# A change to a kernel

A Trainium2 kernel in raw Bass. Each change is traced through the code before it is run; then its result is given, and at the end why.

## The inputs

From the reference program:

~~~python
kernel_name = 'mk_gps_d1_gnn_r8_a2d5f0'
~~~

The reference program's inputs, by name, type and shape:

~~~text
x: float32 [1250, 512]
src: int32 [20000]
dst: int32 [20000]
L0_gnn_W1: float32 [512, 512]
L0_gnn_b1: float32 [512]
L0_gnn_W2: float32 [512, 512]
L0_gnn_b2: float32 [512]
L0_mix_Wq: float32 [512, 512]
L0_mix_Wk: float32 [512, 512]
L0_mix_Wv: float32 [512, 512]
L0_mix_W1: float32 [512, 512]
L0_mix_W2: float32 [512, 512]
L0_ffn_gate_weight: float32 [1, 512, 8]
L0_ffn_experts: float32 [8, 512, 512]
~~~

## The kernel

This version passes the check below. Parts that the changes do not touch are left out, as marked.

~~~python
from contextlib import ExitStack
import numpy as np
import concourse.bass as bass
from concourse import mybir
ALU = mybir.AluOpType
ACT = mybir.ActivationFunctionType
F32 = mybir.dt.float32
F32R = mybir.dt.float32r
BF16 = mybir.dt.bfloat16
F16 = mybir.dt.float16
I32 = mybir.dt.int32
I16 = mybir.dt.int16
U32 = mybir.dt.uint32
I8 = mybir.dt.int8
AX = mybir.AxisListType.X
N, D, E = 1250, 512, 20000
NE, TOPK = 8, 1250 // 8
TT = 125
NT = N // TT
C = D // 128
ET = 125
NE_T = E // ET
W = 17
VISITS = [20, 10, 8, 7] + [6] * 3 + [5] * 5 + [4] * 17 + [3] * 45
NB = len(VISITS)
NV = sum(VISITS)
SIDE = 3
NG = -(-NB // SIDE)
HOTW = SIDE * W * NT
# ... lines 30 to 36 stand in the diff
LN_EPS, CLIP_EPS, SINKHORN = 1e-5, 1e-6, 8
SLOT = TOPK // 2
NS = NE * 2
RING = 6
RADIX = 3
SHIFTS = list(range(27, -1, -RADIX))
WAYS = 2 ** RADIX
HALF = NT // 2
TP = NE_T // 2
EARLY = 2
CUTS = (slice(0, 112), slice(112, TT))
SPLIT_AT = {2: (("w2", 0),), 3: (("w2", 1),), 4: (("w2", 2),), 5: (("w2", 3),), 6: (("w1", 0), ("w1", 1)),
            7: (("w1", 2),), 8: (("w1", 3),)}
KB = 1024
def psum_plan():
    uses, filled, readers, turn = {}, [0] * 8, [[] for _ in range(8)], {}
    def use(name, banks, *read_by):
        k = turn.get(banks, 0)
# ... lines 55 to 57 left out
        filled[b] += 1
        readers[b] = list(read_by)
    low, high = (0, 1, 2, 3), (4, 5, 6, 7)
    def turned(i):
        if i < NT:
            use(f"xt{i}", high, ("xth_ready", i + 1), ("xtl_ready", i + 1))
    turned(0)
    turned(1)
    for i in range(NT):
        use(f"k{i}", low, ("k_stored", i + 1), ("kmax_step", i + 1))
        turned(i + 2)
    for c in range(C):
# ... lines 70 to 76 stand in the diff
    use("ranks", (5,), ("sel_ready", 1))
    use("homes", (6,), ("home_ready", 1))
    use("keys", (5,), ("place_key", 1))
    for c in range(C):
        use(f"vp{c}", (6, 7), ("vph_ready", c + 1), ("vpl_ready", c + 1))
        if c == 0:
            use("ks", (5,), ("krs_ready", 1))
    for c in range(C):
        use(f"cp{c}", low, ("cph_ready", c + 1), ("cpl_ready", c + 1))
    for b in (4, 5):
        uses[f"adj{b}"] = (b, None, readers[b])
        readers[b] = [("adj_hi", NG)]
# ... lines 89 to 122 left out
def block_columns():
    edges = [min(W * b, N) for b in range(NB + 1)]
# ... lines 125 to 134 left out
    return edges, column
# ... lines 136 to 164 left out
def gps_block(nc, x_in, src_t, dst_t, rows_in, gW1T, gb1, gW2T, gb2, WqT, WkT, Wv, mW1, mW2T,
# ... lines 166 to 168 left out
    with ExitStack() as ctx:
        base = nc.sbuf_base + (-nc.sbuf_base) % 32
        def at(name, shape, dt, off):
# ... lines 172 to 174 left out
        def small(name, shape, dt, area):
# ... lines 176 to 179 left out
            return at(name, shape, dt, off / KB)
        def sem(name):
            return ctx.enter_context(nc.semaphore(name))
        def pair(name, shape, off, step=8):
            return at(name + "H", shape, F32R, off), at(name + "L", shape, F32R, off + step)
        X = at("X", [128, NT, D], F32, 0)
# ... lines 186 to 189 left out
        XF = at("XF", [128, NT, D], F32, 100)
        K = at("K", [128, NT, D], F32, 100)
        AT = at("AT", [128, NT, N], F32R, 60)
        TH, TL = pair("T", [128, C, D], 109)
        QTH, QTL = pair("QT", [128, 2, C, 128], 109, 4)
        Q = at("Q", [128, 3, D], F32, 117)
        bias = [at("bias1", [128, D], F32, 123), at("bias2", [128, D], F32, 119)]
        W1H, W1L = pair("W1", [128, C, D], 125)
        VPH, VPL = pair("VP", [128, C, D], 125)
        AL = at("AL", [128, NT, N], I8, 125)
# ... lines 200 to 205 left out
        WKH, WKL = pair("WK", [128, C, D], 173)
        EH, EL = pair("E", [128, 4, D], 173)
        CPH, CPL = pair("CP", [128, C, D], 141)
        diag = at("diag", [128, C, 128], F32, 173)
        RAW_K = at("RAW_K", [128, C, D], F32, 157)
        RAW_2 = at("RAW_2", [128, C, D], F32, 165)
        RAW_A = at("RAW_A", [128, C, D], F32, 189)
        RAW_G2 = at("RAW_G2", [128, C, D], F32, 109)
        ZH = at("ZH", [128, C, N], F32R, 137.25)
        ZL = at("ZL", [128, C, N], F32R, 173)
        AC = at("AC", [128, 2, N - CHUNKS[2][0]], F32R, 192.75)
        Y = at("Y", [128, NT, D], F32, 137.25)
        YT = at("YT", [128, 2, C, TT + 3], F32, 157.5)
        YX = at("YX", [128, RING, 2, D], F32, 137.25)
        FTH = at("FTH", [128, 2, C, SLOT + 2], F32R, 125)
        FTL = at("FTL", [128, 2, C, SLOT + 2], F32R, 128)
        FO = at("FO", [128, 4, D], F32, 100)
        experts_at = [pair(f"WE{e}", [128, C, D], o) for e, o in enumerate((109, 173, 20, 36, 52, 68, 84, 0))]
        WEH, WEL = [p[0] for p in experts_at], [p[1] for p in experts_at]
        RAW_E = [at(f"RAW_E{e}", [128, C, D], F32, o + 8) for e, o in enumerate((109, 173, 20, 36, 52, 68, 84, 0))]
        KMAX = small("KMAX", [128, D], F32, "k")
        ROWS = small("ROWS", [128, 2, 2, ET], I32, "k")
        touch = small("touch", [128, 2, NB], F32, "k")
        below = small("below", [128, NB], F32, "k")
        EDGE = at("EDGE", [128, 2, NE_T], I32, 121)
        KEYS = at("KEYS", [128, 2, NE_T], F32, 117)
        SEL = small("SEL", [128, 2, NV], F16, "p")
# ... lines 233 to 235 left out
        ESUM = small("ESUM", [128, D], F32, "p")
        ident = small("ident", [128, 128], F32, "a")
# ... lines 238 to 243 left out
        keys = at("keys", [128, 3, 2, ET], F16, areas["a"][0] / KB)
        HOT_S = small("HOT_S", [128, RING_A, 128], BF16, "a")
        edge = at("edge", [128, 2, 2, ET], F32, areas["a"][0] / KB)
        HOT_D = small("HOT_D", [128, RING_A * W * NT], BF16, "a")
        RING_S = at("RING_S", [128, RING_B, 128], BF16, 125)
        RING_D = at("RING_D", [128, RING_B, W * NT], BF16, 129)
# ... lines 250 to 252 left out
        grp = small("grp", [128, 2, 2], F32, "a")
# ... lines 254 to 260 left out
        kmt = small("kmt", [128, C], F32, "a")
# ... lines 262 to 277 left out
        before = small("before", [128, NE, NT + 1], BF16, "c")
# ... lines 279 to 296 left out
        MASK = small("MASK", [128, NT, NE, WAYS], BF16, "m")
        THR = small("THR", [128, NE, WAYS], I32, "m")
        MET = small("MET", [128, NE, WAYS], F32, "m")
        RS = small("RS", [128, NT, SLOT], BF16, "m")
        PLACE = small("PLACE", [128, 2, NE, NT], F16, "m")
        GATE = small("GATE", [128, 3, 2, NE, NT], BF16, "m")
        PS = [ctx.enter_context(nc.psum_tensor(f"ps{b}", [128, 512], F32)) for b in range(8)]
        def view(name, chunks=C):
            return PS[plan[name][0]].rearrange("p (c t) -> p c t", c=chunks)
# ... lines 306 to 308 left out
        loads = {n: sem(f"ld_{n}") for n in ("edges", "w1", "w2", "wq", "wv", "b1", "b2", "g1",
                                             "g2", "gate", "pairs", *(f"exp{e}" for e in range(NE)))}
        done = {n: sem(n) for n in (
            "consts rconsts ranges eps_ready w_hi w_lo_dve w_lo_pool exp_hi el_split dve_chain pool_chain var_ready sqrt_ready inv_ready xf_ready xnh_ready "
            "xnl_ready xth_ready xtl_ready grp_ready touched sel_ready home_ready place_key mph_ready mpl_ready "
            "k_stored kmax_step diag_ready rmax_ready q_exp q_ready k_shift k_exp eh_ready el_ready "
            "esum_step krs_ready e_used vph_ready vpl_ready th_ready tl_ready cph_ready "
            "cpl_ready zero_ready keys_ready again_chain marked visited adj_hi q_inv qth_ready qtl_ready mix_added flag_in "
            "flag_ready again_full again_read zh_ready zl_ready ac_ready ac_used h1_biased h1h_ready h1l_ready h2_biased h2h_ready h2l_ready "
            "x_final var2_ready sqrt2_ready inv2_ready y_ready yt_ready yt_used p_ready ind_ready "
            "count_read rank_in tie_ready order_in place_ready route_ready idx_ready gate_in gate_ready st_scratch "
            "st_out fth_ready ftl_ready fo_ready").split()}
        gathered = [sem(f"gathered{r}") for r in range(RING)]
        scattered = [sem(f"scattered{s}") for s in range(4)]
        again = [sem(f"again{s}") for s in range(AGAIN)]
        again_used = [sem(f"again_used{s}") for s in range(AGAIN)]
        splits = {"wk": (RAW_K, WKH, WKL), "w2": (RAW_2, W2H, W2L), "w1": (RAW_A, W1H, W1L),
# ... lines 326 to 332 stand in the diff
        def lo_of(name, c):
            if (name, c) in by_dve:
                return done["w_lo_dve"], by_dve.index((name, c)) + 1
            return done["w_lo_pool"], by_pool.index((name, c)) + 1
        def reads(eng, name):
            eng.wait_ge(full[plan[name][0]], plan[name][1])
        def hot_s(v):
            r = ring_slot(v)
            return HOT_S[0:ET, r, :] if r < RING_A else RING_S[0:ET, r - RING_A, :]
        def hot_d(v, w):
            r = ring_slot(v)
# ... lines 344 to 356 left out
        def _(sp):
# ... lines 358 to 361 left out
            def load_x(i, n=1):
                for p in CUTS:
                    sp.dma_start(X[p, i:i + n, :], tiles(x_in, i, n)[p]).then_inc(ld_x[i], 16)
            def load_weight(name, w):
                sp.dma_start(splits[name][0][:], rows(w)).then_inc(loads[name], 16)
            load_x(0)
            load_x(1)
            for c in range(C):
                sp.dma_start(RAW_K[:, c, :], WkT[128 * c:128 * (c + 1), :]).then_inc(ld_wk[c], 16)
            for i in range(2, NT, 2):
                load_x(i, 2)
# ... lines 373 to 378 stand in the diff
                load_weight(name, w)
            sp.wait_ge(done["cpl_ready"], C)
            sp.dma_start(bias[0][0:TT, :], gb1.rearrange("(a f) -> a f", a=1).broadcast_to([TT, D])).then_inc(loads["b1"], 16)
            sp.wait_ge(done["mix_added"], NT)
            load_weight("g2", gW2T)
            sp.dma_start(EDGE[0:ET, 0, :], src_t).then_inc(loads["pairs"], 16)
            sp.dma_start(EDGE[0:ET, 1, :], dst_t).then_inc(loads["pairs"], 16)
            sp.dma_start(bias[1][0:TT, :], gb2.rearrange("(a f) -> a f", a=1).broadcast_to([TT, D])).then_inc(loads["b2"], 16)
            def store_x(i):
                sp.wait_ge(done["x_final"], i + 1)
                for p in CUTS:
                    sp.dma_start(tiles(out, i)[p], X[p, i:i + 1, :]).then_inc(done["st_out"], 16)
                    sp.dma_start(tiles(scratch, i)[p, :, D:2 * D], X[p, i:i + 1, :]).then_inc(done["st_scratch"], 16)
            def store_y(i):
                sp.wait_ge(done["y_ready"], i + 1)
                for p in CUTS:
                    sp.dma_start(tiles(scratch, i)[p, :, 0:D], Y[p, i:i + 1, :]).then_inc(done["st_scratch"], 16)
            def load_expert(e):
                sp.dma_start(RAW_E[e][:], rows(experts[e])).then_inc(loads[f"exp{e}"], 16)
            reads(sp, f"h2_{NT - 1}")
            sp.wait_ge(done["h2_biased"], NT)
            sp.wait_ge(done["zl_ready"], 3 * C)
            sp.dma_start(gw[:], rows(gate_w[0])).then_inc(loads["gate"], 16)
# ... lines 402 to 406 left out
            reads(sp, f"o{NT - 1}")
            for e in range(EARLY, NE - 1):
                load_expert(e)
            sp.wait_ge(done["st_out"], 16 * len(CUTS) * NT)
            sp.wait_ge(done["st_scratch"], 2 * 16 * len(CUTS) * NT)
            load_expert(NE - 1)
            for s in range(4):
                sp.wait_ge(scattered[s], 16 * (NS // 4))
        @block.gpsimd
        def _(pool):
            count = [0]
            def link(ins):
                count[0] += 1
                ins.then_inc(done["pool_chain"], 1)
                pool.wait_ge(done["pool_chain"], count[0])
            link(nc.gpsimd.memset(ones[:], 1.0))
            link(nc.gpsimd.affine_select(out=ident[:], in_=ones[:], pattern=[[-1, 128]], compare_op=ALU.is_equal,
                                         fill=0.0, base=0, channel_multiplier=1))
            link(nc.gpsimd.affine_select(out=tri[:], in_=ones[:], pattern=[[1, 128]], compare_op=ALU.is_gt,
                                         fill=0.0, base=0, channel_multiplier=-1))
            link(nc.gpsimd.iota(iota[:], [[1, 128]], base=0, channel_multiplier=0,
                                allow_small_or_imprecise_dtypes=True))
            link(nc.gpsimd.iota(start[:], [[W, NB + 1]], base=0, channel_multiplier=0,
                                allow_small_or_imprecise_dtypes=True))
            nc.gpsimd.iota(places[:], [[1, HOTW]], base=1, channel_multiplier=0,
                           allow_small_or_imprecise_dtypes=True).then_inc(done["consts"], 1)
            def split_lo(name, c):
                raw, hi, lo = splits[name]
# ... lines 435 to 450 stand in the diff
            reads(pool, f"mp{C - 1}")
            link(nc.gpsimd.memset(first[:, 0:VISITS[0]], 0.0))
            for s in range(VISITS[1]):
                n = sum(s < x for x in VISITS[1:])
                o = COLUMN[1, s]
                ins = nc.gpsimd.iota(first[:, o:o + n], [[W * NT, n]], base=W * NT, channel_multiplier=0,
                                     allow_small_or_imprecise_dtypes=True)
                if s + 1 < VISITS[1]:
                    link(ins)
            ins.then_inc(done["ranges"], 1)
            for c in range(C):
                split_lo("g2", c)
# ... lines 463 to 492 left out
        def _(pe):
            def opens(name):
                for what, value in plan[name][2]:
                    pe.wait_ge(done[what], value)
                return PS[plan[name][0]]
            def closes(name, ins):
                ins.then_inc(full[plan[name][0]], 1)
            def visits(unit, n):
                for v in VISITS_AT.get((unit, n), ()):
                    b, s = ORDER[v]
                    g = b // SIDE
                    if s == 0 and b % SIDE == 0:
                        if g < 2:
                            opens(f"adj{4 + g}")
# ... lines 507 to 512 left out
            def terms(ps, stationary, moving, first=True, last=True, between=None, at=1, before=None, unit=None, base=0):
                pairs = [(a, b, c) for c in range(C) for a, b in ((0, 0), (0, 1), (1, 0))]
                for n, (a, b, c) in enumerate(pairs):
                    if n == at and between is not None:
                        between()
# ... lines 518 to 521 left out
                    mm = pe.matmul(ps, stationary[a](c), moving[b](c), start=(first and n == 0), stop=(last and n == len(pairs) - 1))
                return mm
            def product(name, ps, stationary, moving, **kw):
                closes(name, terms(ps, stationary, moving, **kw))
# ... lines 526 to 531 left out
            def tile_product(name, i, wh, wl, **kw):
                product(name, opens(name)[0:TT, :], (tile_of(XTH, i), tile_of(XTL, i)), (rows_of(wh), rows_of(wl)), **kw)
            pe.wait_ge(done["zero_ready"], 1)
            for _ in range(WARM):
                pe.matmul(PS[plan["k0"][0]][:, 0:500], HOT_D[:, 0:128], HOT_D[:, 500:1000], start=True, stop=True)
            pe.wait_ge(done["consts"], 1)
            def turn_x(i):
                pe.wait_ge(done["xf_ready"], i + 1)
                opens(f"xt{i}")
                ps = view(f"xt{i}")
                for c in range(C):
                    mm = pe.transpose(ps[:, c, 0:TT], XF[0:TT, i, 128 * c:128 * (c + 1)], ident[0:TT, 0:TT])
                closes(f"xt{i}", mm)
            def wk_ready(c):
                pe.wait_ge(*lo_of("wk", c))
            turn_x(0)
            turn_x(1)
            for i in range(NT):
                pe.wait_ge(done["xtl_ready"], i + 1)
# ... lines 551 to 557 stand in the diff
                    turn_x(i + 2)
            def peak_rows():
# ... lines 560 to 579 stand in the diff
                for h in range(2):
                    pe.matmul(ps, tri[0:TP, 0:TP], touch[0:TP, h:h + 1, :].broadcast_to([TP, 2, NB]), start=(h == 0), stop=False,
                              skip_group_check=True)
                closes("ranks", pe.matmul(ps[:, 1, :], ident[0:TP, 0:TP], touch[0:TP, 0, :], start=False, stop=True,
                                          skip_group_check=True))
            def chosen_tiles():
                pe.wait_ge(done["sel_ready"], 1)
                pe.wait_ge(done["keys_ready"], 1)
                ps = opens("homes")[0:ET, 0:NV]
                for h in range(2):
                    mm = pe.matmul(ps, keys[0:TP, 0, h, :], SEL[0:TP, h, :], start=(h == 0), stop=(h == 1))
                closes("homes", mm)
                ps = opens("keys")[0:ET, 0:NV]
                for h in range(2):
                    for n in (1, 2):
                        mm = pe.matmul(ps, keys[0:TP, n, h, :], SEL[0:TP, h, :], start=(h == 0 and n == 1), stop=(h == 1 and n == 2))
                closes("keys", mm)
            def context(i):
                pe.wait_ge(done["el_ready"], i + 1)
                for c in range(C):
                    ps = opens(f"tt{c}") if i == 0 else PS[plan[f"tt{c}"][0]]
                    f = slice(128 * c, 128 * (c + 1))
                    for n, (x, e) in enumerate(((XNH, EH), (XNH, EL), (XNL, EH))):
                        mm = pe.matmul(ps[:], x[0:TT, i, f], e[0:TT, i % 4, :], start=(i == 0 and n == 0),
                                       stop=(i == NT - 1 and n == 2))
                    if i == NT - 1:
                        closes(f"tt{c}", mm)
                    elif c == C - 1:
                        mm.then_inc(done["e_used"], 1)
# ... lines 609 to 614 left out
            pe.wait_ge(*lo_of("wv", C - 1))
            for c in range(C):
                product(f"vp{c}", opens(f"vp{c}")[:], (block_of(WVH, c), block_of(WVL, c)), (rows_of(MPH), rows_of(MPL)),
                        unit=f"vp{c}")
                if c == 0:
                    pe.wait_ge(done["esum_step"], NT)
                    ps = opens("ks")
                    for f in range(C):
                        mm = pe.matmul(ps[:, f:f + 1], ESUM[0:TT, 128 * f:128 * (f + 1)], ones[0:TT, 0:1], start=True, stop=True)
                    closes("ks", mm)
            def turn_q(i):
                pe.wait_ge(done["q_ready"], i + 1)
                opens(f"qt{i}")
                for c in range(C):
                    mm = pe.transpose(view(f"qt{i}")[:, c, 0:TT], Q[0:TT, i % 3, 128 * c:128 * (c + 1)], ident[0:TT, 0:TT])
                closes(f"qt{i}", mm)
            def mix(i):
                ps = opens(f"xq{i}")[0:TT, :]
# ... lines 633 to 643 left out
            for c in range(C):
                product(f"cp{c}", opens(f"cp{c}")[:], (block_of(TH, c), block_of(TL, c)), (rows_of(VPH), rows_of(VPL)),
                        before=vp_ready if c == 0 else None, unit=f"cp{c}")
            pe.wait_ge(*lo_of("wq", C - 1))
            for i in range(NT):
                tile_product(f"q{i}", i, WQH, WQL, unit=f"q{i}")
# ... lines 650 to 654 left out
            pe.wait_ge(*lo_of("g1", C - 1))
            for i in range(NT):
                tile_product(f"h{i}", i, G1H, G1L, unit=f"h{i}")
# ... lines 658 to 677 left out
            for ch, (c0, c1) in enumerate(CHUNKS):
# ... lines 679 to 687 left out
                for f in range(C):
                    opens(f"z{ch}_{f}")
                    if ch == 0 and f == 0:
                        pe.wait_ge(done["adj_hi"], NG)
                    if ch == 0 and f == 2:
                        pe.wait_ge(done["flag_in"], 1)
                        flag_ps = opens("flag")[0:1, 0:1]
                        pe.matmul(flag_ps, many[0:TT, 1:2], ones[0:TT, 0:1], start=True, stop=False)
                        closes("flag", pe.matmul(flag_ps, over[0:TP, 0:1], ones[0:TP, 0:1], start=False, stop=True))
# ... lines 697 to 701 left out
                with pe.If(large[0] > 0):
# ... lines 703 to 706 left out
                    for k in range(NT):
                        pe.wait_ge(done["ac_ready"], ch * NT + k + 1)
                        for f in range(C):
                            for h in (H1H, H1L):
                                mm = pe.matmul(place(f), h[0:TT, k, 128 * f:128 * (f + 1)], AC[0:TT, k % 2, 0:c1 - c0], start=False, stop=False)
                        mm.then_inc(done["ac_used"], 1)
                with pe.Else():
                    pe.nop()
                for f in range(C):
                    k = NT - 1
                    pe.matmul(place(f), H1H[0:TT, k, 128 * f:128 * (f + 1)], AT[0:TT, k, c0:c1], start=False, stop=False)
                    closes(f"z{ch}_{f}", pe.matmul(place(f), H1L[0:TT, k, 128 * f:128 * (f + 1)], AT[0:TT, k, c0:c1], start=False, stop=True))
            pe.wait_ge(*lo_of("g2", C - 1))
            for i in range(NT):
                span = min(ch for ch, (_, c1) in enumerate(CHUNKS) if c1 >= TT * (i + 1))
                pe.wait_ge(done["zl_ready"], (span + 1) * C)
                product(f"h2_{i}", opens(f"h2_{i}")[0:TT, :], (block_of(ZH, i, TT), block_of(ZL, i, TT)), (rows_of(G2H), rows_of(G2L)))
            def turn_y(i):
                pe.wait_ge(done["y_ready"], i + 1)
                opens(f"yt{i}")
                for c in range(C):
                    mm = pe.transpose(view(f"yt{i}")[:, c, 0:TT], Y[0:TT, i, 128 * c:128 * (c + 1)], ident[0:TT, 0:TT])
                closes(f"yt{i}", mm)
            def logits(i):
                pe.wait_ge(done["yt_ready"], i + 1)
                for c in range(C):
                    mm = pe.matmul(PS[plan["logits"][0]][0:TT, NE * i:NE * (i + 1)], YT[:, i % 2, c, 0:TT], gw[:, c, :],
                                   start=(c == 0), stop=(c == C - 1))
                if i == NT - 1:
                    closes("logits", mm)
                else:
                    mm.then_inc(done["yt_used"], 1)
            def collect(i):
                ps = opens(f"o{i}")[0:TT, :]
# ... lines 741 to 748 left out
                with pe.If(large[0] > 0):
                    for k in range(NT):
                        pe.wait_ge(done["ac_ready"], (3 + i) * NT + k + 1)
                        for h in (H2H, H2L):
                            mm = pe.matmul(ps, AC[0:TT, k % 2, 0:TT], h[0:TT, k, :], start=False, stop=False)
                        mm.then_inc(done["ac_used"], 1)
# ... lines 755 to 757 left out
                closes(f"o{i}", pe.matmul(ps, AT[0:TT, NT - 1, t], H2L[0:TT, NT - 1, :], start=False, stop=True))
# ... lines 759 to 761 left out
            for i in range(NT + 2):
# ... lines 763 to 770 left out
                if i == 2:
                    opens("logits")
                    pe.wait_ge(loads["gate"], 16)
                if i >= 2:
                    logits(i - 2)
            for r in range(SINKHORN):
                pe.wait_ge(done["p_ready"], r + 1)
                closes(f"sink{r}", pe.matmul(opens(f"sink{r}")[0:TT, 0:NE], ones[0:TT, 0:TT], s8[0:TT, 0, :],
# ... lines 779 to 781 left out
            for r in range(len(SHIFTS)):
                ps = opens(f"rad{r}")
                for h in range(2):
                    pe.wait_ge(done["ind_ready"], 2 * r + h + 1)
                    for i in range(HALF * h, HALF * (h + 1)):
                        mm = pe.matmul(ps[0:TT, 0:NE * WAYS], ones16[0:TT, 0:TT], MASK[0:TT, i].rearrange("p e c -> p (e c)"),
                                       start=(i == 0), stop=(i == NT - 1))
                closes(f"rad{r}", mm)
                keep_clock(4, plan["order"][0])
            def ranks(name, sums, marks):
                ps = opens(name)[0:TT, 0:NE * NT].rearrange("p (e i) -> p e i", e=NE)
                pe.matmul(ps, ones16[0:TT, 0:TT], sums[0:TT, :, 0:NT], start=True, stop=False)
                closes(name, pe.matmul(ps, tri16[0:TT, 0:TT], marks[0:TT, :, 1:NT + 1], start=False, stop=True))
# ... lines 795 to 800 left out
            ps = opens("slots")
            for i in range(NT):
                if i % HALF == 0:
                    pe.wait_ge(done["route_ready"], i // HALF + 1)
                mm = pe.matmul(ps[0:SLOT, 0:NS], RS[0:TT, i, :], PLACE[0:TT, :, :, i], start=(i == 0), stop=(i == NT - 1))
            closes("slots", mm)
            keep_clock(7, plan["fo1"][0])
            pe.wait_ge(done["gate_in"], 1)
            ps = opens("gates")
            for i in range(NT):
                mm = pe.matmul(ps[0:SLOT, 0:3 * NS], RS[0:TT, i, :], GATE[0:TT, :, :, :, i], start=(i == 0), stop=(i == NT - 1))
            closes("gates", mm)
# ... lines 813 to 815 left out
            def turn_slot(j):
                pe.wait_ge(gathered[j % RING], 16 * (j // RING + 1))
                opens(f"ft{j}")
                for c in range(C):
                    mm = pe.transpose(view(f"ft{j}")[:, c, 0:SLOT], YX[0:SLOT, j % RING, 0, 128 * c:128 * (c + 1)], ident[0:SLOT, 0:SLOT])
                closes(f"ft{j}", mm)
            def expert(t):
# ... lines 823 to 825 left out
                product(f"fo{t}", opens(f"fo{t}")[0:SLOT, :],
                        (lambda c: FTH[:, t % 2, c, 0:SLOT], lambda c: FTL[:, t % 2, c, 0:SLOT]),
                        (rows_of(WEH[e]), rows_of(WEL[e])),
                        between=(lambda: turn_slot(t + 1)) if t + 1 < NS else None, at=3)
# ... lines 830 to 833 left out
        def _(act):
            def copy(o, i, **kw):
                return nc.scalar.activation(o, i, ACT.Copy, **kw)
            def split_hi(name, c):
                if name == "wk":
                    act.wait_ge(ld_wk[c], 16)
                else:
                    act.wait_ge(loads[name], 16)
                copy(splits[name][1][:, c, :], splits[name][0][:, c, :]).then_inc(done["w_hi"], 1)
            def ps_of(name):
                return PS[plan[name][0]]
            def root(p):
                w = slice(*PARTS[p])
                act.wait_ge(done["var_ready"], p + 1)
                nc.scalar.activation(rstd[0:TT, 1, w], mv[0:TT, w, 1], ACT.Abs_reciprocal_sqrt, bias=eps[0:TT, 0:1]).then_inc(done["sqrt_ready"], 1)
            def round_x(i):
                act.wait_ge(done["xf_ready"], i + 1)
                copy(XNH[0:TT, i, :], XF[0:TT, i, :]).then_inc(done["xnh_ready"], 1)
            def turned_x(i):
                reads(act, f"xt{i}")
                copy(XTH[:, i, :, 0:TT], view(f"xt{i}")[:, :, 0:TT]).then_inc(done["xth_ready"], 1)
# ... lines 855 to 879 stand in the diff
                act.wait_ge(done["k_shift"], i + 1)
                nc.scalar.activation(K[0:TT, i, :], K[0:TT, i, :], ACT.Exp).then_inc(done["k_exp"], 1)
            def round_exp(i):
                act.wait_ge(done["k_exp"], i + 1)
                if i >= 4:
                    act.wait_ge(done["e_used"], i - 3)
                copy(EH[0:TT, i % 4, :], K[0:TT, i, :]).then_inc(done["eh_ready"], 1)
            for c in range(C):
                reads(act, f"mp{c}")
                copy(MPH[:, c, :], ps_of(f"mp{c}")[:]).then_inc(done["mph_ready"], 1)
                exp_k(c)
                round_exp(c)
            for i in range(C, NT):
                exp_k(i)
                if i < 2 * C:
                    split_hi("wv", i - C)
# ... lines 896 to 903 left out
            def groups_ending(unit, first=0, last=24):
                for n in range(first, last):
                    for v in VISITS_AT.get((unit, n), ()):
# ... lines 907 to 915 left out
            for c in range(C):
# ... lines 917 to 919 left out
                split_hi("wq", c)
            def round_q(i):
# ... lines 922 to 924 left out
                copy(QTH[:, i % 2, :, 0:TT], view(f"qt{i}")[:, :, 0:TT]).then_inc(done["qth_ready"], 1)
# ... lines 926 to 930 left out
            for i in range(NT):
# ... lines 932 to 945 left out
                if i == NT - 1:
                    for c in range(C):
                        split_hi("g1", c)
            round_q(NT - 1)
            groups_ending(f"x{NT - 1}")
            for i in range(NT):
# ... lines 952 to 954 left out
                if i == 3:
                    for c in range(C):
                        split_hi("g2", c)
# ... lines 958 to 964 left out
            def copy_yt(i):
# ... lines 966 to 968 left out
                copy(YT[:, i % 2, :, 0:TT], view(f"yt{i}")[:, :, 0:TT]).then_inc(done["yt_ready"], 1)
            def split_expert(e):
                act.wait_ge(loads[f"exp{e}"], 16)
# ... lines 972 to 983 left out
            for j in range(NS):
# ... lines 985 to 987 left out
                copy(FTH[:, j % 2, :, 0:SLOT], view(f"ft{j}")[:, :, 0:SLOT]).then_inc(done["fth_ready"], 1)
        @block.vector
        def _(dve):
            V = nc.vector
            count = [0]
            def link(ins):
                count[0] += 1
                ins.then_inc(done["dve_chain"], 1)
                dve.wait_ge(done["dve_chain"], count[0])
# ... lines 997 to 1011 left out
            def statistics(i):
                if i < 2 or i % 2 == 0:
                    dve.wait_ge(ld_x[i], 16 * len(CUTS))
                return V.bn_stats(stat[0:TT, i, :], X[0:TT, i, :])
            def moments(p, ins):
                link(ins)
                for i in range(*PARTS[p]):
                    ins = V.bn_aggr(mv[0:TT, i, :], stat[0:TT, i, :])
                ins.then_inc(done["var_ready"], 1)
            def normalise(p):
                after("sqrt_ready", p + 1)
                if PARTS[p][1] - PARTS[p][0] == 1:
                    inverse_root(PARTS[p][0], "inv_ready")
                else:
                    inverse_roots(slice(*PARTS[p]), "inv_ready")
                after("inv_ready", p + 1)
                for i in range(*PARTS[p]):
                    V.tensor_scalar(XF[0:TT, i, :], X[0:TT, i, :], mv[0:TT, i, 0:1], rstd[0:TT, 2, i:i + 1],
                                    ALU.subtract, ALU.mult).then_inc(done["xf_ready"], 1)
            def x_left(i):
                after("xth_ready", i + 1)
                V.tensor_tensor(XTL[:, i, :, 0:TT], view(f"xt{i}")[:, :, 0:TT], XTH[:, i, :, 0:TT].bitcast(F32),
                                ALU.subtract).then_inc(done["xtl_ready"], 1)
            def split_lo(name, c):
                raw, hi, lo = splits[name]
                dve.wait_ge(*hi_of(name, c))
                V.tensor_tensor(lo[:, c, :], raw[:, c, :], hi[:, c, :].bitcast(F32), ALU.subtract).then_inc(done["w_lo_dve"], 1)
            def peak(i):
                after("k_stored", i + 1)
                ps = ps_of(f"k{i}")[0:TT, :]
                if i == 0:
                    V.tensor_copy(KMAX[0:TT, :], ps).then_inc(done["kmax_step"], 1)
                else:
                    after("kmax_step", i)
                    V.tensor_tensor(KMAX[0:TT, :], ps, KMAX[0:TT, :], ALU.max).then_inc(done["kmax_step"], 1)
# ... lines 1047 to 1091 stand in the diff
                link(V.tensor_scalar(part, a, WHOLE, None, ALU.subtract))
                link(V.scalar_tensor_tensor(home, part, -float(TT), src, ALU.mult, ALU.add))
                link(V.scalar_tensor_tensor(place, dst, float(NT), part, ALU.mult, ALU.add))
            def row_keys():
                src, dst = ROWS[0:TP, 0], ROWS[0:TP, 1]
                a, part = edge[0:TP, 0], edge[0:TP, 1]
                edge_keys(src, dst, a, part, keys[0:TP, 0], a)
                link(V.tensor_scalar(keys[0:TP, 1], a, 1.0, None, ALU.add))
                V.scalar_tensor_tensor(keys[0:TP, 2], a, 1.0, keys[0:TP, 1], ALU.add, ALU.subtract).then_inc(done["keys_ready"], 1)
            def touched_blocks():
                for h in range(2):
                    link(V.tensor_scalar(below[0:TP, :], start[0:TP, 0:NB], grp[0:TP, 1, h:h + 1], None, ALU.is_le))
                    link(V.scalar_tensor_tensor(touch[0:TP, h, :], start[0:TP, 1:NB + 1], grp[0:TP, 0, h:h + 1], below[0:TP, :],
                                                ALU.is_gt, ALU.mult))
                dve.sem_inc(done["touched"], 1)
            def choose_tiles():
                reads(dve, "ranks")
                ps = ps_of("ranks")[0:TP, 0:2 * NB].rearrange("p (h b) -> p h b", h=2)
                for s in range(VISITS[1]):
                    n = sum(s < x for x in VISITS[1:])
                    o = COLUMN[1, s]
                    V.scalar_tensor_tensor(SEL[0:TP, :, o:o + n], ps[:, :, 1:n + 1], float(s), touch[0:TP, :, 1:n + 1],
                                           ALU.is_equal, ALU.mult)
                head = [TP, 2, VISITS[0]]
                link(V.tensor_tensor(SEL0[0:TP], ps[:, :, 0:1].broadcast_to(head), iota[0:TP, 0:VISITS[0]].unsqueeze(1).broadcast_to(head),
                                     ALU.is_equal))
                V.tensor_tensor(SEL[0:TP, :, 0:VISITS[0]], SEL0[0:TP], touch[0:TP, :, 0:1].broadcast_to(head), ALU.mult)
                after("ranges", 1)
                link(V.tensor_tensor(left[0:TP], ps, turns[0:TP].unsqueeze(1).broadcast_to([TP, 2, NB]), ALU.is_ge))
                dve.sem_inc(done["sel_ready"], 1)
            def tiles_left():
                link(V.tensor_tensor(left[0:TP], left[0:TP], touch[0:TP], ALU.mult))
                V.tensor_reduce(over[0:TP, 0:1], left[0:TP].rearrange("p h b -> p (h b)"), AX, ALU.add)
# ... lines 1125 to 1127 left out
            def mix_left(c):
                after("mph_ready", c + 1)
                V.tensor_tensor(MPL[:, c, :], ps_of(f"mp{c}")[:], MPH[:, c, :].bitcast(F32), ALU.subtract).then_inc(done["mpl_ready"], 1)
            def shift(i):
                if i == 0:
                    reads(dve, "kmb")
                after("k_stored", i + 1)
                V.tensor_tensor(K[0:TT, i, :], K[0:TT, i, :], ps_of("kmb")[0:TT, :], ALU.subtract).then_inc(done["k_shift"], 1)
            def exp_left(i):
                after("eh_ready", i + 1)
                V.tensor_tensor(EL[0:TT, i % 4, :], K[0:TT, i, :], EH[0:TT, i % 4, :].bitcast(F32), ALU.subtract).then_inc(done["el_ready"], 1)
            def add_exp(i):
                after("k_exp", i + 1)
                if i == 0:
                    ins = V.tensor_copy(ESUM[0:TT, :], K[0:TT, 0, :])
                else:
                    after("esum_step", i)
# ... lines 1145 to 1159 stand in the diff
            shift(2)
            exp_left(1)
            mix_left(3)
            shift(3)
            for i in range(2, NT):
                exp_left(i)
                if i + 2 < NT:
                    shift(i + 2)
                if i == 3:
                    choose_tiles()
                if i == 5:
                    tiles_left()
                add_exp(i - 2)
                if C <= i < 2 * C:
                    split_lo("wv", i - C)
# ... lines 1175 to 1208 left out
            def q_peak(i):
                reads(dve, f"q{i}")
                V.tensor_reduce(rmax[0:TT, i:i + 1], ps_of(f"q{i}")[0:TT, :], AX, ALU.max, negate=True).then_inc(done["rmax_ready"], 1)
# ... lines 1212 to 1214 left out
            def q_left(i):
                after("qth_ready", i + 1)
                V.tensor_tensor(QTL[:, i % 2, :, 0:TT], view(f"qt{i}")[:, :, 0:TT], QTH[:, i % 2, :, 0:TT].bitcast(F32),
# ... lines 1218 to 1230 left out
            split_lo("wq", 0)
# ... lines 1232 to 1234 left out
            split_lo("wq", 1)
# ... lines 1236 to 1238 left out
            split_lo("wq", 2)
# ... lines 1240 to 1242 left out
            split_lo("wq", 3)
# ... lines 1244 to 1250 left out
            for i in range(NT + 1):
# ... lines 1252 to 1268 left out
                if i == NT - 1:
                    for c in range(C):
                        split_lo("g1", c)
# ... lines 1272 to 1282 left out
            dve.wait_ge(loads["b1"], 16)
# ... lines 1284 to 1291 left out
            dve.wait_ge(loads["pairs"], 32)
            after("adj_hi", NG)
            link(V.tensor_reduce(many[0:TT, 0:1], odeg[0:TT], AX, ALU.add))
# ... lines 1295 to 1343 left out
            dve.wait_ge(loads["b2"], 16)
# ... lines 1345 to 1368 left out
            for r in range(SINKHORN):
                V.tensor_reduce(s8[t, 0, :], P8[t].rearrange("p i e -> p e i"), AX, ALU.add).then_inc(done["p_ready"], 1)
# ... lines 1371 to 1373 left out
                link(V.tensor_reduce(s10[t, 0, :], P8[t], AX, ALU.add))
                link(V.reciprocal(s10[t, 1, :], s10[t, 0, :]))
                link(V.tensor_tensor(P8[t], P8[t], s10[t, 1, :].unsqueeze(2).broadcast_to([TT, NT, NE]), ALU.mult))
            for r in range(len(SHIFTS)):
# ... lines 1378 to 1386 left out
                link(V.tensor_reduce(kth[t], MET[t], AX, ALU.max))
# ... lines 1388 to 1398 left out
            with nc.allow_low_precision(reason="a count up to NT is exact"):
                link(V.tensor_reduce(equal[t, :, 0], above[t], AX, ALU.add))
# ... lines 1401 to 1408 left out
            link(V.tensor_reduce(top[t], taken[t].rearrange("p e i -> p i e"), AX, ALU.max))
# ... lines 1410 to 1415 left out
            link(V.tensor_reduce(rank[t, 0, :], w8[t].rearrange("p e i -> p i e"), AX, ALU.add))
# ... lines 1417 to 1421 left out
            for h in range(2):
                ins = V.tensor_tensor(PLACE[t, h], fin, tokh[t, h, :].unsqueeze(1).broadcast_to([TT, NE, NT]), ALU.mult)
# ... lines 1424 to 1430 left out
            link(V.tensor_reduce(gres[t, 0, :], w8[t].rearrange("p e i -> p i e"), AX, ALU.add))
# ... lines 1432 to 1443 left out
            for n in range(3):
                for h in range(2):
                    ins = V.tensor_tensor(GATE[t, n, h], fin, gh[t, n, h, :].unsqueeze(1).broadcast_to([TT, NE, NT]), ALU.mult)
            ins.then_inc(done["gate_in"], 1)
            reads(dve, "gates")
            V.tensor_reduce(tokv[u, 1, :], ps_of("gates")[u, 0:3 * NS].rearrange("p (n c) -> p c n", n=3), AX,
# ... lines 1450 to 1452 left out
            def expert_left(e, n):
                after("exp_hi", e + 1)
                half = slice(C // 2 * n, C // 2 * (n + 1))
                ins = V.tensor_tensor(WEL[e][:, half, :], RAW_E[e][:, half, :], WEH[e][:, half, :].bitcast(F32),
# ... lines 1457 to 1461 left out
            for j in range(NS + 1):
                if j < NS:
                    after("fth_ready", j + 1)
                    V.tensor_tensor(FTL[:, j % 2, :, 0:SLOT], view(f"ft{j}")[:, :, 0:SLOT], FTH[:, j % 2, :, 0:SLOT].bitcast(F32),
# ... lines 1466 to 1477 left out
def kernel(**inputs):
# ... lines 1479 to 1484 left out
    def edges(name):
# ... lines 1486 to 1488 left out
    host = {
        "x": _np.asarray(inputs["x"]), "src_t": edges("src"), "dst_t": edges("dst"),
# ... lines 1491 to 1507 left out
~~~

## The check

Each version is built for the chip and then run in the instruction-level simulator with its race detector on. The run must end, and the outputs must be finite and agree with the reference within bounds. A version can fail by a data race, a semaphore race, a deadlock, NaN or inf, wrong values, a read of memory that it has not written, or a refusal by the build. The simulator fills memory that was never written with NaN and refuses most reads of bytes that still belong to an earlier tile.

## Change 1, to the kernel above

~~~diff
--- before.py
+++ after.py
@@ -30,7 +30,7 @@
 RING_A, RING_B = 6, 16
 AGAIN = 2
 WHOLE = 1.5 * 2.0 ** 23
-WARM = 16
+WARM = 11
 CHUNKS = [(0, 416), (416, 832), (832, N)]
 PARTS = [(0, 1), (1, 2), (2, 4), (4, 7), (7, NT)]
 EXACT = 4096.0
@@ -70,7 +70,7 @@
         use(f"mp{c}", (4, 5, 6), ("mph_ready", c + 1), ("mpl_ready", c + 1))
         if c == 0:
             use("kmt", (7,), ("diag_ready", 1))
-        if c == 1:
+        if c == 2:
             use("kmb", (7,), ("k_shift", NT))
     for c in range(C):
         use(f"tt{c}", low, ("th_ready", c + 1), ("tl_ready", c + 1))
@@ -326,7 +326,7 @@
                   "wv": (RAW_A, WVH, WVL), "wq": (RAW_A, WQH, WQL), "g1": (RAW_A, G1H, G1L),
                   "g2": (RAW_G2, G2H, G2L)}
         chunks = [(n, c) for n in splits for c in range(C)]
-        by_dve = [("wk", 0), ("wk", 1)] + [(n, c) for n in ("wv", "wq", "g1") for c in range(C)]
+        by_dve = [("wk", 0), ("w1", 1), ("w1", 3)] + [(n, c) for n in ("wv", "wq", "g1") for c in range(C)]
         by_pool = [x for x in chunks if x not in by_dve]
         def hi_of(name, c):
             return done["w_hi"], chunks.index((name, c)) + 1
@@ -373,6 +373,7 @@
             sp.dma_start(ROWS[0:TP], rows_in).then_inc(loads["edges"], 16)
             load_weight("w2", mW2T)
             load_weight("w1", mW1)
+            sp.wait_ge(*lo_of("w1", 2))
             for last, name, w in (("w1", "wv", Wv), ("wv", "wq", WqT), ("wq", "g1", gW1T)):
                 sp.wait_ge(*hi_of(last, C - 1))
                 sp.wait_ge(*lo_of(last, C - 1))
@@ -435,16 +436,29 @@
                 pool.wait_ge(*hi_of(name, c))
                 nc.gpsimd.tensor_tensor(lo[:, c, :], raw[:, c, :], hi[:, c, :].bitcast(F32),
                                         ALU.subtract).then_inc(done["w_lo_pool"], 1)
-            split_lo("wk", 2)
-            split_lo("wk", 3)
-            for i in range(NT):
+            def rest_of_x(i):
                 pool.wait_ge(done["xnh_ready"], i + 1)
                 nc.gpsimd.tensor_tensor(XNL[0:TT, i, :], XF[0:TT, i, :], XNH[0:TT, i, :].bitcast(F32),
                                         ALU.subtract).then_inc(done["xnl_ready"], 1)
-                for name, c in SPLIT_AT.get(i - 2, ()):
-                    split_lo(name, c)
-            for name, c in SPLIT_AT[NT - 2]:
-                split_lo(name, c)
+            for c in range(1, C):
+                split_lo("wk", c)
+            pool.wait_ge(done["xf_ready"], PARTS[2][1])
+            rest_of_x(0)
+            rest_of_x(1)
+            pool.wait_ge(done["xf_ready"], PARTS[3][1])
+            for i in range(2, 6):
+                rest_of_x(i)
+            split_lo("w2", 0)
+            pool.wait_ge(done["xf_ready"], NT)
+            rest_of_x(6)
+            split_lo("w2", 1)
+            rest_of_x(7)
+            split_lo("w2", 2)
+            split_lo("w2", 3)
+            rest_of_x(8)
+            split_lo("w1", 0)
+            rest_of_x(9)
+            split_lo("w1", 2)
             for v in sorted(set(VISITS)):
                 b = VISITS.index(v)
                 link(nc.gpsimd.memset(turns[:, b:b + VISITS.count(v)], float(v)))
@@ -551,7 +565,7 @@
                 if i == 0:
                     tile_product("k0", 0, WKH, WKL, before=wk_ready)
                 elif i == 1:
-                    tile_product("k1", 1, WKH, WKL, between=lambda: turn_x(2), at=9)
+                    tile_product("k1", 1, WKH, WKL, between=lambda: turn_x(2), at=7)
                 else:
                     tile_product(f"k{i}", i, WKH, WKL)
                 if i >= 1 and i + 2 < NT:
@@ -560,20 +574,22 @@
                 pe.wait_ge(done["diag_ready"], 1)
                 closes("kmb", pe.matmul(opens("kmb")[0:TT, :], ones[:, 0:TT], diag[:].rearrange("p c f -> p (c f)"),
                                         start=True, stop=True))
+            def peaks_turned():
+                pe.wait_ge(done["kmax_step"], NT)
+                opens("kmt")
+                for f in range(C):
+                    mm = pe.transpose(view("kmt")[:, f, 0:TT], KMAX[0:TT, 128 * f:128 * (f + 1)], ident[0:TT, 0:TT])
+                closes("kmt", mm)
+            pe.wait_ge(*lo_of("w1", 2))
             pe.wait_ge(*lo_of("w1", C - 1))
             for c in range(C):
                 ps = opens(f"mp{c}")
                 def add_one(k):
                     if k == 1:
                         pe.matmul(ps[:, 128 * c:128 * (c + 1)], ident[:], ident[:], start=False, stop=False)
+                between, at = ((peaks_turned, 9), (None, 0), (peak_rows, 1), (None, 0))[c]
                 product(f"mp{c}", ps[:], (block_of(W1H, c), block_of(W1L, c)), (rows_of(W2H), rows_of(W2L)), before=add_one,
-                        between=peak_rows if c == 1 else None, at=8)
-                if c == 0:
-                    pe.wait_ge(done["kmax_step"], NT)
-                    opens("kmt")
-                    for f in range(C):
-                        mm = pe.transpose(view("kmt")[:, f, 0:TT], KMAX[0:TT, 128 * f:128 * (f + 1)], ident[0:TT, 0:TT])
-                    closes("kmt", mm)
+                        between=between, at=at)
             def tile_ranks():
                 pe.wait_ge(done["touched"], 1)
                 ps = opens("ranks")[0:TP, 0:2 * NB].rearrange("p (h b) -> p h b", h=2)
@@ -855,25 +871,26 @@
             act.wait_ge(done["eps_ready"], 1)
             nc.scalar.activation(eps[0:TT, 1:2], eps[0:TT, 0:1], ACT.Abs_reciprocal_sqrt)
             root(0)
+            split_hi("wk", 0)
+            turned_x(0)
+            split_hi("wk", 1)
             root(1)
-            split_hi("wk", 0)
-            split_hi("wk", 1)
-            turned_x(0)
             split_hi("wk", 2)
+            split_hi("wk", 3)
             turned_x(1)
-            split_hi("wk", 3)
             round_x(0)
             round_x(1)
             root(2)
             for i in range(NT):
+                if i + 2 < NT:
+                    turned_x(i + 2)
+                if i in (1, 3):
+                    root(3 + i // 2)
                 reads(act, f"k{i}")
                 act.wait_ge(done["xnl_ready"], i + 1)
                 copy(K[0:TT, i, :], ps_of(f"k{i}")[0:TT, :]).then_inc(done["k_stored"], 1)
                 if i + 2 < NT:
-                    turned_x(i + 2)
                     round_x(i + 2)
-                if i in (1, 3):
-                    root(3 + i // 2)
                 for name, c in SPLIT_AT.get(i, ()):
                     split_hi(name, c)
             def exp_k(i):
@@ -1047,45 +1064,47 @@
             V.memset(eps[:], LN_EPS).then_inc(done["eps_ready"], 1)
             V.memset(HOT_D[:], 1.0)
             V.memset(zero[:], 0.0).then_inc(done["zero_ready"], 1)
+            def edges_of_tiles():
+                dve.wait_ge(loads["edges"], 16)
+                V.tensor_reduce(grp[0:TP, 0, :], ROWS[0:TP, 1], AX, ALU.min)
+                link(V.tensor_reduce(grp[0:TP, 1, :], ROWS[0:TP, 1], AX, ALU.max))
             moments(0, statistics(0))
+            normalise(0)
             moments(1, statistics(1))
-            normalise(0)
-            normalise(1)
             split_lo("wk", 0)
             x_left(0)
-            split_lo("wk", 1)
+            normalise(1)
+            statistics(2)
             x_left(1)
-            statistics(2)
             moments(2, statistics(3))
             normalise(2)
             statistics(4)
+            statistics(5)
             x_left(2)
-            statistics(5)
             moments(3, statistics(6))
-            peak(0)
             x_left(3)
             normalise(3)
+            peak(0)
             x_left(4)
+            statistics(7)
             peak(1)
-            statistics(7)
+            x_left(5)
             peak(2)
             statistics(8)
-            x_left(5)
+            moments(4, statistics(9))
+            x_left(6)
+            normalise(4)
             peak(3)
-            moments(4, statistics(9))
-            normalise(4)
-            x_left(6)
+            x_left(7)
             peak(4)
-            x_left(7)
+            edges_of_tiles()
+            x_left(8)
             peak(5)
-            dve.wait_ge(loads["edges"], 16)
-            V.tensor_reduce(grp[0:TP, 0, :], ROWS[0:TP, 1], AX, ALU.min)
-            link(V.tensor_reduce(grp[0:TP, 1, :], ROWS[0:TP, 1], AX, ALU.max))
-            x_left(8)
+            split_lo("w1", 1)
+            x_left(9)
             peak(6)
-            x_left(9)
-            for i in range(7, NT):
-                peak(i)
+            split_lo("w1", 3)
+            peak(7)
             def edge_keys(src, dst, a, part, home, place, link=link):
                 link(V.tensor_scalar(a, src, float(TT // 2), 1.0 / TT, ALU.subtract, ALU.mult))
                 link(V.tensor_scalar(a, a, WHOLE, None, ALU.add))
@@ -1145,15 +1164,17 @@
                     ins = V.tensor_tensor(ESUM[0:TT, :], ESUM[0:TT, :], K[0:TT, i, :], ALU.add)
                 ins.then_inc(done["esum_step"], 1)
             row_keys()
-            touched_blocks()
+            peak(8)
+            peak(9)
             reads(dve, "kmt")
             link(V.tensor_reduce(kmt[:], view("kmt")[:, :, 0:TT], AX, ALU.max))
             for c in range(C):
                 ins = V.tensor_scalar(diag[:, c, :], ident[:], kmt[:, c:c + 1], None, ALU.mult)
             ins.then_inc(done["diag_ready"], 1)
+            touched_blocks()
             mix_left(0)
+            mix_left(1)
             shift(0)
-            mix_left(1)
             shift(1)
             exp_left(0)
             mix_left(2)
~~~

### Trace

**1. Hunks in order.**
- `WARM` 16 to 11: fewer warm-up matmuls on k0's bank.
- `psum_plan`: `kmb` (bank 7) is booked beside mp2 instead of mp1.
- `by_dve`: wk1 leaves; w1 chunks 1 and 3 join. This renumbers `w_lo_dve` and `w_lo_pool`.
- SP: one extra wait on `lo_of("w1", 2)` before the RAW_A reloads.
- Pool: explicit order of splits and `rest_of_x`, with waits on `xf_ready` 4, 7 and 10.
- PE: turn of x2 inside k1 at 7; kmt transposes inside mp0 at 9; `peak_rows` inside mp2 at 1; extra w1 wait.
- ACT: prologue reordered; `turned_x(i+2)` and `root` move ahead of the k store.
- DVE: prologue reordered; `edges_of_tiles`, w1 splits, peaks 8 and 9 and `touched_blocks` move; `mix_left(1)` goes ahead of `shift(0)`.

**2. Split numbering.** ACT issues hi splits wk0..3, then by `SPLIT_AT` w2 0..3, w1 0..3. That is the `chunks` order, so w1,3 is `w_hi` 12. The DVE list is wk0, (w1,1), (w1,3), wv...; the code issues wk0, then w1,1 after `peak(5)`, then w1,3 after `peak(6)`: values 1, 2, 3. The Pool list is wk1, wk2, wk3, w2 0..3, w1,0, w1,2, g2...; the Pool code issues exactly that, so w1,2 is value 9. The numbers match.

**3. Is RAW_A reloaded while a w1 split still reads it?** SP waits on Pool 9 (w1,2, after w1,0), on `hi_of("w1", 3)` = 12 and on DVE 3 (w1,3, after w1,1). All eight readers are covered. PE holds the same two lo waits before mp0, and Pool 9 also covers w2's lo parts.

**4. PSUM plan.** xt0..xt9 use banks 4,5,6,7,4,5,6,7,4,5. mp0..mp3 use 4,5,6,4. kmt and kmb use 7. Bank 7 is filled by xt3, xt7, kmt, kmb in both plan and PE order, so kmt is fill 3 and kmb fill 4. kmt opens on xt7's readers (8, 8), kmb on `diag_ready` 1. The insertions into mp0 and mp2 write a different bank from the product they interrupt, so no open group loses its written-bits.

**5. Prologue, first trips.** DVE runs `normalise(0)` after `root(0)`; PE turns x0; ACT splits wk0 and copies x0, then wk1, then `root(1)`. `moments(1)` precedes DVE's wait for wk0, so `root(1)` has its `var_ready` 2. `x_left(0)` has xth 1 before `normalise(1)`. `root(2)` follows `round_x(1)` and needs `var_ready` 3, which DVE gives after `x_left(1)`; ACT reached xth 2 before that. Pool waits for `xf_ready` 4, given by `normalise(2)` before any k store is needed. No cycle.

**6. Middle trips.** ACT i=1 copies x3, then `root(3)` needs `var_ready` 4; DVE gives it after `x_left(2)`, whose xth 3 came in trip 0. ACT i=3 copies x5, then `root(4)` needs `var_ready` 5; DVE first needs `x_left(5)` (xth 6, just made) and `peak(2)` (`k_stored` 3, trip 2). `k_stored` 3 needs `xnl_ready` 3, and Pool's wait for `xf_ready` 7 is met by `normalise(3)` already. Clear.

**7. Last trips.** Pool's w2,3 needs ACT trip 5; `rest_of_x(8)` needs `round_x(8)` in trip 6; w1,0 needs trip 6; `rest_of_x(9)` needs trip 7. ACT trip 9 needs `xnl_ready` 10, reachable. DVE's w1,1 needs trip 6 and w1,3 needs trip 8; k8 needs `kmax_step` 5 and k9 needs 6, from `peak(4)` and `peak(5)`, both issued earlier. `peak(8)` and `peak(9)` after `row_keys` give `kmax_step` 10, which `peaks_turned` wants inside mp0. kmt then closes, and diag is written after `peak(9)`, hence after k9 has finished with the WK bytes under it.

**8. Do mp products and diag block each other?** mp0 and mp1 need no diag. DVE's `diag_ready` follows kmt. `kmb` closes inside mp2. Up to here every wait is met.

**9. Does `mix_left(1)` before `shift(0)` still find its partner?** DVE now issues:
`mix_left(0)`, `mix_left(1)`, `shift(0)`, `shift(1)`.
`mix_left(1)` begins `after("mph_ready", 2)`. The body of `after` is left out, but its use everywhere is a wait for that count. The ACT loop is not in the diff:
`copy(MPH[:, c, :], ...).then_inc(done["mph_ready"], 1)`, `exp_k(c)`, `round_exp(c)`.
At c=0 ACT makes `mph_ready` 1 and enters `exp_k(0)`, which does `act.wait_ge(done["k_shift"], i + 1)`, that is `k_shift` ≥ 1. The only increment of `k_shift` printed is in `shift(i)` on DVE, and `shift(0)` is queued behind `mix_left(1)`. `mph_ready` 2 comes from ACT at c=1, behind `exp_k(0)`. The ScalarE and VectorE queues are strict FIFO according to the Trainium skill's PSUM page, so neither can step past its wait. DVE waits for ACT, and ACT for DVE.

The old order, mix 0, shift 0, mix 1, shift 1, gave `k_shift` 1 before asking for `mph_ready` 2. That pairing is what the swap breaks.

**10. What the others do.** PE can finish mp1 and mp2 (bank 6 is free, diag is ready), and mp3 can open since `mph_ready` 1 and `mpl_ready` 1 exist. None of that increments `k_shift` or `mph_ready`, so nothing frees the pair.

**11. Remaining places.** `touched_blocks` now follows diag and still sits before the stuck point; it reads `grp` long after its link. `row_keys` writes `edge` only after `peak(7)`, far behind the warm matmuls that read `HOT_D`. The placements of XNH, XNL and XT are in left-out lines, so the moved writes to them cannot be checked against RAW_K.

**12. Weighing.** The printed parts before mp0 show no race or wrong count. The cycle of step 9 holds on every schedule, because it lies between two in-order queues with fixed waits. The forecast is a deadlock, with DVE at `mph_ready` 2 and ACT at `k_shift` 1.

Verdict before the run: it deadlocks (chance of passing: 2 in 100).

### Result

The version deadlocked.

~~~text
DeadlockException: Deadlock detected!
simulate(): machine quiescent with 30 timeline(s) still parked — deadlock:
  core 0 I-233: parked on SemWait { wait: SyncWait { sync_type: semaphore, id: 141, ant_name: Some("w_hi"), wait_mode: sem_ge_imm, wait_value: Some(16), wait_reg: None }, receive_overhead_ns: 0 }
  core 0 I-437: parked on SemWait { wait: SyncWait { sync_type: semaphore, id: 141, ant_name: Some("w_hi"), wait_mode: sem_ge_imm, wait_value: Some(25), wait_reg: None }, receive_overhead_ns: 35 }
  core 0 I-5095: parked on SemWait { wait: SyncWait { sync_type: semaphore, id: 169, ant_name: Some("k_shift"), wait_mode: sem_ge_imm, wait_value: Some(1), wait_reg: None }, receive_overhead_ns: 8 }
[cut]
~~~

## Trying a fix

Step 9 found this fault. I-5095, parked on `k_shift` at 1, matches ACT's `exp_k(0)`; I-233 at `w_hi` 16 and I-437 at 25 fit later waits for wv3 and g2,0. The message is cut before any `mph_ready` line. `shift(0)` must precede `mix_left(1)`.

~~~diff
--- before.py
+++ after.py
@@ -1174,6 +1174,6 @@
             touched_blocks()
             mix_left(0)
+            shift(0)
             mix_left(1)
-            shift(0)
             shift(1)
             exp_left(0)
~~~

`shift(0)` now gives `k_shift` 1 before DVE asks for `mph_ready` 2. Its own wait, `kmb`, closes inside mp2, which uses bank 6 and needs only mp1 issued and `diag_ready` 1, so no new cycle arises. No count or space changes. The remaining risk is a race in left-out placements that the deadlock hid, chiefly behind the moved prologue, splits and `touched_blocks`. Chance of passing: 86 in 100.

The patched version passed the check.

The run confirms that `shift(0)` before `mix_left(1)` cures the deadlock in the simulator; the patched version was not run on a chip. It adds no wait and gives up only that swap from change 1.

## Why change 1 failed

Each engine's program meets its waits in order, so two waits that each need an increment queued behind the other can never be met; here they are VectorE's wait for `mph_ready` 2 and ScalarE's wait for `k_shift` 1. Before the change, `shift(0)` stood between the two mix steps and protected these lines. The Trainium skill's page on debugging hangs names unsatisfiable semaphore waits as a cause, so a chip would hang too (not run).

The trace in hindsight. The forecast was right, and by the real cause. Step 9 decided it, and step 10 showed that PE could not free the pair. Step 9 rests on the left-out body of `after`, as it says; step 4 rests on the left-out bank choice and fill recording in `use`. Step 11 left the placement of XNH, XNL and XT against RAW_K open. The patched version keeps all of change 1 except the swap, so the simulator accepts those parts together; that settles nothing for the chip.

To carry over. When a change reorders steps on one engine that trade semaphores with another engine, write both engines' waits and increments side by side in program order, and check that neither waits for an increment that stands, in the other's program, behind a wait that only a later step of its own can meet.
